# A change to a kernel

A Trainium2 kernel in raw Bass. Each change is traced through the code before it is run; then its result is given, and at the end why.

## The inputs

From the reference program:

~~~python
kernel_name = 'mk_conv_attn_hybrid_d2_conv_nchw96_f8f633'
~~~

The reference program's inputs, by name, type and shape:

~~~text
x: float32 [8, 96, 64, 64]
L0_conv_ln1_g: float32 [96]
L0_conv_ln1_b: float32 [96]
L0_conv_skip_scale: float32 [96]
L0_conv_ln2_g: float32 [96]
L0_conv_ln2_b: float32 [96]
L0_conv_skip_scale2: float32 [96]
L0_conv_in_proj_w: float32 [384, 96]
L0_conv_conv2d_w: float32 [192, 1, 3, 3]
L0_conv_conv2d_b: float32 [192]
L0_conv_x_proj_w: float32 [4, 38, 192]
L0_conv_dt_projs_w: float32 [4, 192, 6]
L0_conv_dt_projs_b: float32 [4, 192]
L0_conv_A_logs: float32 [768, 16]
L0_conv_Ds: float32 [768]
L0_conv_out_norm_g: float32 [192]
L0_conv_out_norm_b: float32 [192]
L0_conv_out_proj_w: float32 [96, 192]
L0_conv_cab_w1: float32 [32, 96, 3, 3]
L0_conv_cab_b1: float32 [32]
L0_conv_cab_w2: float32 [96, 32, 3, 3]
L0_conv_cab_b2: float32 [96]
L0_conv_ca_w1: float32 [3, 96, 1, 1]
L0_conv_ca_b1: float32 [3]
L0_conv_ca_w2: float32 [96, 3, 1, 1]
L0_conv_ca_b2: float32 [96]
L1_attn_Wqkv: float32 [96, 288]
L1_attn_bqkv: float32 [288]
L1_attn_Wff: float32 [96, 96]
L1_attn_bff: float32 [96]
L1_ffn_W1: float32 [384, 96]
L1_ffn_b1: float32 [384]
L1_ffn_W2: float32 [96, 384]
L1_ffn_b2: float32 [96]
~~~

## The kernel

This version passes the check below. Parts that the changes do not touch are left out, as marked.

~~~python
import concourse.bass as bass
import numpy as np
from concourse import mybir
from contextlib import ExitStack
from itertools import accumulate
F32 = mybir.dt.float32
BF16 = mybir.dt.bfloat16
F16 = mybir.dt.float16
F8 = mybir.dt.float8e5
ALU = mybir.AluOpType
ACT = mybir.ActivationFunctionType
AX_X = mybir.AxisListType.X
NB, C, H, W = 8, 96, 64, 64
L = H * W
DI = 2 * C
DA = 128
DR = DI - DA
NS = 16
RANK = 6
XR3 = 3 * (RANK + 2 * NS)
NDIR = 4
DT0, C_ROW, XROWS = 2 * NS, 4 * NS, 6 * NS
PIECE = DT0 + 2 * RANK
LATE = 16
GROUPS = 32
# ... lines 26 to 31 left out
CH = 512
NCH = L // CH
RPC = CH // W
# ... lines 35 to 41 left out
SLOTS = 2
# ... lines 43 to 49 left out
BY_DVE, BY_POOL, TURNED = "dbt"
# ... lines 51 to 55 left out
TRING = 2
# ... lines 57 to 89 left out
def build(nc, x, weights, phase_weights, setup_weights, out, gate_dram, gn_dram):
# ... lines 91 to 94 left out
    x3_col, post_col = pcols["w_x3"][0], pcols["cab1"][0]
# ... lines 96 to 125 left out
    def big(name, slot, parts=128):
# ... lines 127 to 135 left out
    def phase_col(t, name, p=128):
        first, shape = pcols[name]
        first -= post_col if first >= post_col else x3_col if first >= x3_col else 0
# ... lines 139 to 148 left out
    x_tok = at("x_tok", [128, GROUPS, C], F32, B2 + 1536)
    tok_stats = at("tok_stats", [128, GROUPS, 6], F32, C0 + 512)
    tok = {n: at("tok_" + n, [128, GROUPS], F32, C0 + 512 + 768 + 128 * i)
# ... lines 152 to 160 left out
    w_xp = at("w_xp", [128, 5, 128], F32, C0 + 512 + 25088)
    conv_diag = at("conv_diag", [128, PE_TAPS, 128], F32, C0 + 512 + 20480)
    rest = at("rest", [PIECE, SLOTS, CH], F32, C0 + 512)
    ua = big("ua", 0)
    ur = big("ur", KB16)
    parts = at("parts", [XR3, NDIR, L], BF16, 2 * KB16)
    HALF = KB16 // 2
    conv_acc = at("conv_acc", [128, SC], F32, 5 * KB16)
    conv_tap = at("conv_tap", [128, 2, CH], F32, 5 * KB16 + SC * 4)
    ur_rows = at("ur_rows", [128, L // 2], F32, 2 * KB16 + HALF)
    ur_cols = at("ur_cols", [DR, W, HH], F32, 3 * KB16 + HALF)
    xf_nat = big("xf_nat", B0, XROWS)
    xf_col = [at(f"xf_col{i}", [XROWS, L // 2], F32, o) for i, o in enumerate((C0 + 512 + 12288, 5 * KB16 + HALF))]
    hi, mid, low = ([at(f"{n}{i}", [PIECE, L], BF16, o) for i, o in enumerate(where)]
                    for n, where in (("hi", (B1, 4 * KB16)), ("mid", (B1 + HALF, 4 * KB16 + HALF)),
                                     ("low", (C0 + 512 + 4096, 5 * KB16))))
# ... lines 177 to 200 left out
    cpad = at("cpad", [C, H + 2, W], F32, B0)
    hs = at("hs", [C, H + 2, W], F32, B1)
# ... lines 203 to 206 left out
    post_w = at("post_w", [128, n_pcols - post_col], F32, C0 + 512 + 20480)
# ... lines 208 to 212 left out
    kv = at("kv", [128, GROUPS, 2 * C], F32, B0)
# ... lines 214 to 217 left out
    KB1 = CH * 2
    h16 = at("h16", [128, 2, MT, CH], F16, B0)
    h16b = at("h16b", [128, 2, MT, CH], F16, B0 + 6 * KB1)
    h8 = at("h8", [128, 2, MT, CH], F8, B0 + 12 * KB1)
    y16 = at("y16", [C, 2, CH], F16, B0 + 15 * KB1)
    y16b = at("y16b", [C, 2, CH], F16, B0 + 17 * KB1)
    q1 = at("q1", [C, 2, CH], F8, B0 + 19 * KB1)
    setup = at("setup", [128, n_scols], F32, 0)
    dt_r = at("dt_r", [XR3, 8, 128], F32, KB16)
    w_x3_sb = at("w_x3_sb", [128, post_col - x3_col], F32, 2 * KB16)
    w_x3_up = at("w_x3_up", [128, post_col - x3_col], F32, 3 * KB16)
    with ExitStack() as ctx:
        ps2 = [ctx.enter_context(nc.psum_tensor(f"ps{i}", [128, SC], F32)) for i in range(4)]
        ps = [[t[:, s * CH:(s + 1) * CH] for s in range(SLOTS)] for t in ps2]
        setup_names = """w_loaded setup_act setup_dve setup_pool""".split()
        prep_names = """w_in_loaded x_turned gn_scaled gn_ready ln1_unit unit_turned ln1_ready pads_zero xi_mm xi_out mix_mm xr_out za_mm za_out zr_out halo_mm
        gn_stored gates_ready gate_r_stored gate_a_stored conv_mm conv_taps u_ready conv_r conv_p conv_sum ur_ready
        ur_in ur_cols_in xp_mm xp_hi xp_out xp_rest xp_mid xp_low parts_zero bc_stored parts_in pre_mm delta_made delta_ready du_ready b_mm decayed dbu_ready
# ... lines 236 to 246 left out
        S = {n: ctx.enter_context(nc.semaphore(n)) for n in names}
# ... lines 248 to 250 left out
        def load_tok(sp, b, tok_in):
            for g in range(GROUPS):
                sp.dma_start(x_tok[:, g, :], xt[b * GROUPS + g]).then_inc(tok_in, 16)
# ... lines 254 to 263 left out
        def token_moments(dve):
            dve.wait_ge(S["tok_parts"], NCH)
            even, odd = tok_stats[:, :, 1], tok_stats[:, :, 4]
            dve.tensor_tensor(tok["apart"][:, :], even, odd, ALU.subtract).then_inc(S["tok_dve"], 1)
# ... lines 268 to 277 left out
        def group_mean(pe):
            pe.wait_ge(S["tok_dve"], 5)
            pe.matmul(gn_bank[:, 0:GROUPS], col("ones_di"), tok["mean"][:, :], start=True, stop=True)\
              .then_inc(S["tok_mean_mm"], 1)
        def group_second(dve):
            dve.wait_ge(S["tok_mean_mm"], 1)
            dve.tensor_scalar(tok["gmean"][:, :], gn_bank[:, 0:GROUPS], DI / 128, None, ALU.mult).then_inc(S["tok_dve"], 1)
            dve.wait_ge(S["tok_dve"], 7)
            dve.tensor_tensor(tok["off"][:, :], tok["mean"][:, :], tok["gmean"][:, :], ALU.subtract).then_inc(S["tok_dve"], 1)
# ... lines 287 to 290 left out
        def group_var(pe):
            pe.wait_ge(S["tok_dve"], 10)
            pe.matmul(gn_bank[:, GROUPS:2 * GROUPS], col("ones_di"), tok["second"][:, :], start=True, stop=True)\
              .then_inc(S["tok_var_mm"], 1)
        def group_root(act):
            act.wait_ge(S["tok_var_mm"], 1)
            act.activation(tok["scale"][:, :], gn_bank[:, GROUPS:2 * GROUPS], ACT.Ln, bias=col("eps"), scale=DI / 128)\
# ... lines 298 to 318 left out
               .then_inc(S["tok_dve"], 1)
        with nc.Block() as block:
            @block.sync
            def _(sp):
                sp.dma_start(wt[:, :], weights).then_inc(S["w_loaded"], 16)
# ... lines 324 to 344 stand in the diff
                group_second(dve)
                group_shift(dve)
                token_affine(dve)
                nc.vector.tensor_copy(conv_w[:, :], scol(setup, "conv_w"))
                low, up = col("ident")[:, 0:DR], col("ident")[:, DR:128]
                nc.vector.tensor_tensor(fold_w[:, 0:DR], low, up, ALU.add)
                nc.vector.tensor_tensor(fold_w[:, DR:128], low, up, ALU.add)
                for half in range(2):
                    nc.vector.tensor_copy(sel[:, :, half * 128:half * 128 + 128],
                                          scol(setup, "sel", XR3)[:, half, :].unsqueeze(2).broadcast_to([XR3, NS, 128]))
                src = scol(setup, "dt_w", XR3)
                nc.vector.tensor_copy(dt_w[:, 0, :, :], src).then_inc(S["setup_dve"], 1)
                dve.wait_ge(S["setup_dve"], 1)
                nc.vector.tensor_tensor(dt_r[:, :, :], src, dt_w[:, 0, :, :], ALU.subtract).then_inc(S["setup_dve"], 1)
# ... lines 359 to 361 left out
                nc.vector.tensor_tensor(dt_w[:, 2, :, :], dt_r[:, :, :], dt_w[:, 1, :, :], ALU.subtract)
# ... lines 363 to 372 left out
                nc.vector.tensor_copy(b2_q[:, :], b2_q8[:, :])
                dve.wait_ge(S["setup_act"], 1)
                nc.vector.tensor_scalar(a_neg[:, :, :], a_neg[:, :, :], -1.0, None, ALU.mult)
                dve.wait_ge(S["setup_pool"], 1)
                w3, w3_up = phase_col(w_x3_sb, "w_x3"), phase_col(w_x3_up, "w_x3")
# ... lines 378 to 384 stand in the diff
                                last = nc.vector.tensor_copy(w_xp[lo_p:hi_p, i, to:to + count],
                                                             from_[lo_p:hi_p, st, src, first:first + count])
# ... lines 387 to 393 stand in the diff
            def _(pool):
                pool.memset(w_xp[:, :, :], 0.0).then_inc(S["setup_pool"], 1)
        with nc.Block() as block:
            @block.sync
            def _(sp):
# ... lines 399 to 402 left out
        def sl(j):
            return slice(j * CH, (j + 1) * CH)
        def rows(j, by=0):
            return slice(j * RPC + by, j * RPC + by + RPC)
        def rc(ap):
            return ap.rearrange("p (r w) -> p r w", w=W)
# ... lines 409 to 416 left out
        def ln_sum(pe, j, src, ready, bank, freed, done):
            pe.wait_ge(ready, j + 1)
            wait_free(pe, freed, j)
            pe.matmul(bank[0:C, :], col("ones_c", C), src[0:C, sl(j)], start=True, stop=True).then_inc(done, 1)
        def ln_center(dve, j, src, bank, mean_mm, cen, centered):
            dve.wait_ge(mean_mm, j + 1)
            dve.tensor_tensor(cen[:, sl(j)], src[0:C, sl(j)], bank[0:C, :], ALU.subtract).then_inc(centered, 1)
# ... lines 424 to 426 left out
        def ln_root(act, j, bank, var_mm, root, logged, done, p=C):
# ... lines 428 to 434 left out
        def prep_a(img):
            bank = dict(zip(("turn0", "turn1", "unit0", "unit1", "za", "halo", "xi", "mix"), sum(ps, [])))
            with nc.Block() as block:
                @block.sync
                def _(sp):
                    for to, from_, count in ((0, 0, 128 + DR), (128 + DR, 384, DR), (128 + 2 * DR, 128, DR),
                                             (128 + 3 * DR, 256, 128)):
                        sp.dma_start(w_in_sb[:, to:to + count], phase_weights[:, from_:from_ + count])\
                          .then_inc(S["w_in_loaded"], 16)
                    sp.dma_start(w_xp[:, :, :].rearrange("p i c -> p (i c)"), xp_dram).then_inc(S["w_in_loaded"], 16)
# ... lines 445 to 454 left out
                def _(act):
# ... lines 456 to 466 left out
                    def z_out(j):
                        act.wait_ge(S["za_mm"], j + 1)
                        act.copy(gate_a[:, sl(j)], bank["za"]).then_inc(S["za_out"], 1)
                        act.wait_ge(S["mix_mm"], j + 1)
                        p = slice(DR, 128) if j < NCH // 2 else slice(0, DR)
                        act.copy(gate_r[p, sl(j % (NCH // 2))], bank["mix"][p, :]).then_inc(S["zr_out"], 1)
                    staggered((1, unit), (3, affine), (5, z_out))
                @block.vector
                def _(dve):
# ... lines 476 to 489 left out
                    def x_out(j):
# ... lines 491 to 493 left out
                        dve.tensor_copy(pad_a[:, rows(j, 1), 1:W + 1], rc(bank["xi"])).then_inc(S["xi_out"], 1)
                        dve.wait_ge(S["mix_mm"], j + 1)
                        p = slice(0, DR) if j < NCH // 2 else slice(DR, 128)
                        dve.tensor_copy(pad_r[p, rows(j % (NCH // 2), 1), 1:W + 1], rc(bank["mix"][p, :]))\
                           .then_inc(S["xr_out"], 1)
                        if j == NCH // 2:
                            dve.wait_ge(S["halo_mm"], 1)
                            dve.tensor_copy(pad_r[DR:128, 0, 1:W + 1], bank["halo"][DR:128, 0:W])
                            dve.tensor_copy(pad_r[0:DR, HH + 1, 1:W + 1], bank["halo"][0:DR, W:2 * W])
                    staggered((0, normalise), (4, x_out))
                @block.tensor
                def _(pe):
# ... lines 506 to 519 left out
                    def in_proj(j):
# ... lines 521 to 523 left out
                        low, up = w_in[:, 128:256], w_in[:, 128 + DR:256 + DR]
# ... lines 525 to 529 left out
                        pe.matmul(bank["mix"], low if j < NCH // 2 else up, cen1[:, sl(j)], start=True, stop=True)\
                          .then_inc(S["mix_mm"], 1)
                        if j == NCH // 2:
                            pe.matmul(bank["halo"][:, 0:W], up, cen1[:, j * CH - W:j * CH], start=True, stop=True)
                            pe.matmul(bank["halo"][:, W:2 * W], low, cen1[:, j * CH:j * CH + W], start=True, stop=True)\
# ... lines 535 to 539 left out
        def to_parts(eng, o, p, g, piece):
            return eng.dma_start(parts[(3 * o + p) * NS:(3 * o + p + 1) * NS, 2 * g, :],
                                 piece[o][NS * g:NS * g + NS, :])
        def to_parts_dt(eng, o, p, g, piece):
            return eng.dma_start(parts[6 * NS + p * RANK:6 * NS + (p + 1) * RANK, 2 * g + o, :],
                                 piece[o][DT0 + RANK * g:DT0 + RANK * g + RANK, :])
        def to_rows(eng, o, part, g, kind):
            row = NS * g if kind == 0 else C_ROW + NS * g
            if o == 0:
# ... lines 549 to 554 stand in the diff
            def conv_bank(i):
                return conv_ring[i % len(conv_ring)]
            with nc.Block() as block:
                @block.sync
                def _(sp):
# ... lines 560 to 566 left out
                    half_of = ur[DR:128, :].rearrange("p (w h) -> p w h", h=H)
                    sp.dma_start(half_of[:, :, 0:HH], ur_cols[:, :, :]).then_inc(S["ur_cols_in"], 16)
                    sp.dma_start(ur[0:DR, 0:L // 2], ur_rows[0:DR, :]).then_inc(S["ur_in"], 16)
                    sp.dma_start(ur[0:DR, L // 2:L], ur_rows[DR:128, :]).then_inc(S["ur_in"], 16)
                    sp.wait_ge(S["gates_ready"], NCH)
                    sp.dma_start(gate_dram[0:DA, L // 2:L], gate_a[:, L // 2:L]).then_inc(S["gate_a_stored"], 16)
                    sp.wait_ge(S["xp_hi"], NCH)
                    for g in range(2):
                        to_parts(sp, 0, 0, g, hi).then_inc(S["parts_in"], 16)
                        to_parts_dt(sp, 0, 0, g, hi).then_inc(S["parts_in"], 16)
                    sp.wait_ge(S["xp_out"], NCH)
                    for g in range(2):
                        for kind in range(2):
                            to_rows(sp, 0, 0, g, kind).then_inc(S["bc_stored"], 16)
                    sp.wait_ge(S["xp_mid"], NCH)
                    for g in range(2):
                        to_parts(sp, 0, 1, g, mid).then_inc(S["parts_in"], 16)
                        to_parts_dt(sp, 0, 1, g, mid).then_inc(S["parts_in"], 16)
                    sp.wait_ge(S["xp_low"], NCH)
# ... lines 586 to 597 stand in the diff
                    def tap_times(t):
                        tap = pad_r[:, t // 3:t // 3 + POOL_ROWS, t % 3:t % 3 + W]
                        pool.tensor_scalar(rc(conv_tap[:, t % 2, :] if t else conv_acc[:, 0:CH]), tap,
                                           col("conv_wr")[:, t:t + 1], None, ALU.mult).then_inc(S["conv_p"], 1)
                    tap_times(0)
                    tap_times(1)
                    for t in range(1, 9):
                        if t > 1:
                            pool.wait_ge(S["conv_sum"], t - 1)
                        if t < 8:
                            tap_times(t + 1)
# ... lines 609 to 619 stand in the diff
                        wait_free(pe, S["u_ready"], i, len(conv_ring))
                        for s in range(SLOTS):
                            j = i * SLOTS + s
                            for t in range(PE_TAPS):
                                mm = pe.matmul(conv_bank(i)[:, s * CH:(s + 1) * CH], conv_diag[:, t, :],
                                               pad_a[:, rows(j, t // 3), t % 3:t % 3 + W],
                                               start=(t == 0), stop=(t == PE_TAPS - 1))
                        mm.then_inc(S["conv_mm"], 1)
                    def project_a(i):
                        o, j = divmod(i, NCH)
                        if i >= 2 * SLOTS:
                            pe.wait_ge(S["xp_rest"], i - 2 * SLOTS + 1)
                            pe.wait_ge(S["xp_out"], i - 2 * SLOTS + 1)
                        out_ = xp_bank[i % (2 * SLOTS)]
                        if o == 0:
# ... lines 635 to 652 stand in the diff
                    pe.wait_ge(S["ur_ready"], 2)
                    for i in range(2 * SLOTS):
                        project_r(i)
                    for i in range(2 * SLOTS, 2 * NCH):
                        project_a(i)
                        project_r(i)
                @block.scalar
                def _(act):
                    def u_out(i):
                        act.wait_ge(S["conv_taps"], (9 - PE_TAPS) * (i + 1))
                        act.activation(ua[:, i * SC:(i + 1) * SC], conv_bank(i)[:, :], ACT.Silu,
# ... lines 664 to 669 left out
                    def ur_out(src, first, count):
                        bias = col("conv_b", 128, 1)
                        act.activation(ur_rows[:, first * W:(first + count) * W], src, ACT.Silu, bias=bias)
                        turned = ur_cols[:, :, :].rearrange("p w h -> p h w")[:, first:first + count, :]
                        act.activation(turned, rc(src[0:DR, :]), ACT.Silu, bias=bias[0:DR, :])
                        here = ur[DR:128, :].rearrange("p (w h) -> p h w", h=H)[:, HH + first:HH + first + count, :]
                        return act.activation(here, rc(src[DR:128, :]), ACT.Silu, bias=bias[DR:128, :])
# ... lines 677 to 689 left out
                    gates(NCH - 1)
                    u_out(3)
                    def take(i):
                        o, j = divmod(i, NCH)
# ... lines 694 to 711 stand in the diff
                        if before:
                            acc, first, last = rc(conv_acc[:, CH:SC]), POOL_ROWS, POOL_ROWS + OWN_ROWS
                        else:
                            acc, first, last = rc(ps2[2][:, :]), POOL_ROWS + OWN_ROWS, HH
                        tap = pad_r[:, first + t // 3:last + t // 3, t % 3:t % 3 + W]
                        weight = col("conv_wr")[:, t:t + 1]
                        if t == 0:
                            dve.tensor_scalar(acc, tap, weight, None, ALU.mult).then_inc(S["conv_r"], 1)
                        else:
                            dve.wait_ge(S["conv_r"], before + t)
                            dve.scalar_tensor_tensor(acc, tap, weight, acc, ALU.mult, ALU.add)\
                               .then_inc(S["conv_r"], 1)
                    def a_taps(i):
                        acc = rc(conv_bank(i)[:, :])
                        for k, t in enumerate(range(PE_TAPS, 9)):
                            first = i * SLOTS * RPC + t // 3
                            tap = pad_a[:, first:first + SLOTS * RPC, t % 3:t % 3 + W]
# ... lines 729 to 743 left out
                    a_taps(3)
                    def remainder(i):
                        o, j = divmod(i, NCH)
                        dve.wait_ge(S["xp_hi"], i + 1)
# ... lines 748 to 760 stand in the diff
                        if i > 0:
                            lowest(i - 1)
        def scan():
            pb, pc, py = ps2[0:2], ps2[2], ps2[3]
            def chunk_at(T, c):
                return c if T < 3 else NSC - 1 - c
            def span(first, n):
                return slice(first, first + n)
            def chunk(t, T, at):
                if T % 3 == 1:
                    return t[:, :].rearrange("p (h w) -> p w h", w=W)[:, span(at * (SC // H), SC // H), :]
                return t[:, span(at * SC, SC)]
            def like(t, T):
                return t.rearrange("p (w h) -> p w h", h=H) if T % 3 == 1 else t
            def part_cols(at, k, q, own=slice(0, XR3)):
                return parts[own, k, span(at * SC + q * CH, CH)]
# ... lines 777 to 803 left out
            with nc.Block() as block:
                @block.sync
                def _(sp):
# ... lines 807 to 815 left out
                    def steps(T, c, previous, following):
                        g = c + T * NSC
                        at = chunk_at(T, c)
                        if T == 0 and following[0] == 1:
                            sp.wait_ge(S["bc_stored"], 12 * 16)
# ... lines 821 to 830 left out
                    def late(i):
                        if i < 4:
                            to_rows(sp, 1, 1, i // 2, i % 2).then_inc(S["bc_stored"], 16)
                        else:
                            p = (i - 4) // 4
                            which = to_parts if i % 2 == 0 else to_parts_dt
                            which(sp, 1, p, i // 2 % 2, (hi, mid, low)[p]).then_inc(S["parts_in"], 16)
                    def spread_b(T, at, g, n):
# ... lines 839 to 844 stand in the diff
                @block.tensor
                def _(pe):
                    pe.sem_inc(S["summed"], CREDIT)
                    def spread(T, at, bank, n):
                        first = (0, 128, 64)[T % 3]
                        own = slice(0, 3 * NS) if T == 0 else slice(0, XR3)
                        for q in range(2):
                            mm = pe.matmul(bank[:, q * CH:(q + 1) * CH], sel[own, n, first:first + 128],
                                           part_cols(at, 2 * (T // 3), q, own), start=True, stop=True)
                        return mm
                    def pre_dt(T, at):
                        ways = [(2 * (T // 3) + T % 3,) * 2] if T % 3 < 2 else \
                            [(2 * (T // 3) + h, 4 + 2 * (T // 3) + h) for h in range(2)]
                        own = slice(6 * NS, XR3) if T == 0 else slice(0, XR3)
                        for q in range(2):
                            for i, (k, w) in enumerate(ways):
                                for p in range(3):
                                    mm = pe.matmul(pc[:, q * CH:(q + 1) * CH], dt_w[own, p, w, :],
# ... lines 863 to 865 left out
                    def turn_b(T, at, g):
                        pe.wait_ge(S["delta_ready"], g + 1)
                        own = slice(0, 3 * NS) if T == 0 else slice(0, XR3)
                        first, count = orders(T)[0] * 128, len(orders(T))
                        for j in range(BLOCKS):
                            block_cols = parts[own, 2 * (T // 3), span(at * SC + j * 128, 128)]
                            to = 16 * j
                            for few in TURNS[T % 3]:
                                states = sel[own, few, first:first + 128 * count:128]
                                columns = len(range(NS)[few]) * count
                                out_ = pc[:, to:to + columns].rearrange("p (i o) -> p i o", o=count)
                                mm = pe.matmul(out_, block_cols, states, start=True, stop=True)
# ... lines 878 to 885 left out
                    def turn_back(g, n):
                        pe.wait_ge(S["dbut_made"], so_far(TURNED, g, n))
                        src = dbu_t[so_far(TURNED, g, n) % TRING]
                        for j in range(BLOCKS):
                            mm = pe.transpose(pb[n % 2][:, j * 128:(j + 1) * 128], src[:, j, :], col("ident"))
                        mm.then_inc(S["turned"], 1)
                    def add_up(g, n):
# ... lines 893 to 898 left out
                        for q in range(2):
                            mm = pe.matmul(py[:, q * CH:(q + 1) * CH], col("ident"),
                                           state[:, slot(g, n), q * CH:(q + 1) * CH],
                                           start=(n == 0), stop=(n == NS - 1))
                        mm.then_inc(S["summed"], 1)
                    def add_y(T, at):
                        old = (ua, None, ur, ya, None, yr)[T]
                        for q in range(2):
                            o = py[:, q * CH:(q + 1) * CH]
                            if T % 3 == 1:
                                by_col = ya[:, :].rearrange("p (h w) -> p w h", w=W)[:, rows(2 * at + q), :]
                                pe.matmul(rc(o), col("ident"), by_col, start=False, stop=False)
# ... lines 911 to 913 left out
                    def steps(T, c, previous, following):
                        g = c + T * NSC
                        at = chunk_at(T, c)
                        for n in range(NS):
# ... lines 918 to 931 left out
                                turn_b(0, 0, 0)
                            if g == 0 and n == 1:
                                turn_du(0)
                            if n == PRE_AT and following:
                                next_at = chunk_at(*following)
# ... lines 937 to 942 stand in the diff
                            if n == DUT_AT and following:
                                turn_du(g + 1)
                    pre_dt(0, 0)
                    each_chunk(steps)
                    for n in range(SUMS_AT[0][0], NS):
                        add_up(6 * NSC - 1, n)
                @block.scalar
                def _(act):
                    for q in ("carried", "y_taken"):
                        act.sem_inc(S[q], CREDIT)
                    def take_y(T, at, g):
                        if g == 0:
                            act.wait_ge(S["parts_in"], 24 * 16)
                            act.wait_ge(S["bc_stored"], 12 * 16)
                        act.wait_ge(S["summed"], (g + 1) * NS + CREDIT)
                        if T == 5:
                            act.copy(y5[0:DR, span(at * SC, SC)], py[0:DR, :])
                            by_row = y5[DR:128, :].rearrange("p (h w) -> p h w", w=W)
                            last = act.copy(by_row[:, :, span(at * (SC // H), SC // H)],
                                            py[DR:128, :].rearrange("p (w h) -> p h w", h=H))
                        else:
                            last = act.copy(chunk(yr if T == 2 else ya, T, at), like(py[:, :], T))
                        last.then_inc(S["y_taken"], 1)
                    def carry_on(T, g, n):
                        last = SC - 1 if T < 3 else 0
                        act.wait_ge(S["scanned"], g * NS + n + 1 + CREDIT)
                        act.copy(carry[:, n:n + 1], state[:, slot(g, n), last:last + 1]).then_inc(S["carried"], 1)
# ... lines 970 to 975 left out
                    def delta_out(g):
                        act.wait_ge(S["du_ready"], g + 1)
                        act.wait_ge(S["decayed"], max(g - 1, 0) * NS)
                        act.copy(delta[:, g % 2, :], pc[:, :]).then_inc(S["delta_ready"], 1)
                    def b_out(T, g):
                        count = turned_columns(T)
                        act.wait_ge(S["bt_mm"], g + 1)
                        act.copy(b_t[:, g % 2, :, 0:count],
                                 pc[:, 0:16 * BLOCKS].rearrange("p (j i) -> p j i", i=16)[:, :, 0:count])\
                           .then_inc(S["bt_out"], 1)
                    def du_out(g):
# ... lines 987 to 989 left out
                        act.copy(du_t[:, :, :], pc[:, :].rearrange("p (j d) -> p j d", d=128))\
                           .then_inc(S["dut_out"], 1)
                    def times_b(T, g, n, half):
                        turn = so_far(TURNED, g, n)
                        if half == 0:
# ... lines 995 to 1000 left out
                        for j in range(half * BLOCKS // 2, (half + 1) * BLOCKS // 2):
                            for o in range(count):
                                i = turned_states(T).index(n) * count + o
                                part = slice(o * wide, (o + 1) * wide)
                                last = act.activation(dbu_t[turn % TRING][:, j, part], du_t[:, j, part], ACT.Copy,
                                                      scale=b_t[:, g % 2, j, i:i + 1])
                        if half == 1:
                            last.then_inc(S["dbut_made"], 1)
                    def turned_products(T, g, at_step, ahead):
                        for n, halves in TURN_AT[T % 3].items():
                            for half, when in enumerate(halves):
                                if when == at_step and (when > n) == ahead and made(g, n) == TURNED:
                                    times_b(T, g, n, half)
# ... lines 1014 to 1048 left out
                def _(dve):
                    dve.sem_inc(S["scanned"], CREDIT)
                    def u_of(T, at):
                        return chunk(ur if T % 3 == 2 else ua, T, at)
# ... lines 1053 to 1060 left out
                    def steps(T, c, previous, following):
                        g = c + T * NSC
                        after = (following[0], chunk_at(*following)) if following else None
                        way = slice(None, None, 1 if T < 3 else -1)
# ... lines 1065 to 1094 left out
                        dve.wait_ge(S["carried"], (6 * NSC - 1) * NS + n + 1 + CREDIT)
                        dve.wait_ge(S[f"c_in_{n % CRING}"], c_landed(5, NSC - 1, n))
                        here = state[:, slot(6 * NSC - 1, n), :]
                        dve.tensor_tensor(here, here, c_sb[:, n % CRING, :], ALU.mult).then_inc(S["tail_weighted"], 1)
                @block.gpsimd
# ... lines 1100 to 1105 stand in the diff
                        pool.wait_ge(S["b_in_0"], b_landed(g, n))
                        if before:
                            h, m = [x for x in order_of if made(*x) == BY_POOL][before - 1]
                            pool.wait_ge(S["scanned"], h * NS + m + 1 + CREDIT)
# ... lines 1110 to 1123 left out
        def post(img, b):
# ... lines 1125 to 1130 left out
            with nc.Block() as block:
                @block.sync
                def _(sp):
                    for part, here in ((slice(0, FIRST * CH), "back_first"), (slice(FIRST * CH, L), "back_in")):
# ... lines 1135 to 1137 left out
                    sp.dma_start(post_w[:, :], phase_weights[:, post_col:n_pcols]).then_inc(S["back_in"], 16)
# ... lines 1139 to 1144 left out
                    for i in range(STORES):
                        sp.wait_ge(S["y_ready"], NCH // STORES * (i + 1))
                        part = slice(i * L // STORES, (i + 1) * L // STORES)
                        sp.dma_start(img(ov)[:, part], x3[:, part])\
                          .then_inc(S["stored" if i < STORES - 1 else "last_stored"], 16)
                    if b + 1 < NB:
                        sp.wait_ge(S["x_tok_in"], 16 * GROUPS)
                @block.tensor
                def _(pe):
# ... lines 1154 to 1172 left out
                    def cab1(j):
# ... lines 1174 to 1180 left out
                        for t in range(3):
                            mm = pe.matmul(bank[f"cab1_{j % 2}"][0:C, :], phase_col(post_w, "cab1", C)[:, t, :],
                                           cpad[:, rows(j, t), :], start=(t == 0), stop=(t == 2))
# ... lines 1184 to 1191 left out
                    def cab2(j):
# ... lines 1193 to 1197 left out
                        for t in range(3):
                            mm = pe.matmul(bank[f"cab2_{j % 2}"][0:C, :], phase_col(post_w, "cab2", C)[:, t, :],
                                           hs[:, rows(j, t), :], start=(t == 0), stop=(t == 2))
# ... lines 1201 to 1229 left out
                    def kv_sum(j):
                        pe.wait_ge(S["kv_copied"], 2 * j + 2)
                        for t in range(4 * j, 4 * j + 4):
                            mm = pe.matmul(bank["kvt"][0:C, 0:C], kv[:, t, C:2 * C], kv[:, t, 0:C],
                                           start=(t == 0), stop=(t == GROUPS - 1))
# ... lines 1235 to 1287 left out
                def _(act):
                    ln_exp_tables(act)
                    def yr_copy(j):
                        act.wait_ge(S["yr_mm"], j + 1)
                        act.copy(yrc[:, sl(j)], bank[f"yr{j % 2}"][0:DR, :]).then_inc(S["yr_copied"], 1)
# ... lines 1293 to 1296 left out
                    def ln2_affine(j):
                        act.wait_ge(S["ln2_unit"], j + 1)
                        act.activation(cpad[:, rows(j, 1), :], rc(cen2[:, sl(j)]), ACT.Identity,
                                       bias=col("ln2", C, 1), scale=col("ln2", C, 0)).then_inc(S["ln2_ready"], 1)
                    def gelu(j):
# ... lines 1302 to 1304 left out
                        for i in range(3):
                            dst, src = (slice(1, W), slice(0, W - 1)) if i == 0 else \
# ... lines 1307 to 1349 left out
                    act.copy(m_sb[:, :], bank["m"][0:C, 0:C]).then_inc(S["m_out"], 1)
                    def half(j):
                        if j >= 2:
                            act.wait_ge(S["h_biased"], j - 1)
                        for m in range(MT):
                            act.wait_ge(S["h_mm"], j * MT + m + 1)
                            act.copy(h16[:, j % 2, m, :], bank[f"h{m}"]).then_inc(S["h_half"], 1)
                    def y_half(j):
# ... lines 1358 to 1360 left out
                        act.copy(y16[:, j % 2, :], bank["y"][0:C, :]).then_inc(S["y_half"], 1)
# ... lines 1362 to 1368 left out
                def _(pool):
                    for j in range(NCH):
# ... lines 1371 to 1373 left out
                        if j == 4:
                            pool.wait_ge(S["gated"], 1)
                            pool.memset(cpad[:, 0:1, :], 0.0).then_inc(S["cpad_zero"], 1)
                            pool.memset(cpad[:, H + 1:H + 2, :], 0.0).then_inc(S["cpad_zero"], 1)
# ... lines 1378 to 1388 left out
                def _(dve):
# ... lines 1390 to 1397 left out
                        dve.scalar_tensor_tensor(ya[:, sl(j)], ya[:, sl(j)], col("on")[:, 0, 0:1], rs[:, sl(j)],
                                                 ALU.mult, ALU.mult).then_inc(S["on_unit"], 1)
                        dve.scalar_tensor_tensor(yrc[:, sl(j)], yrc[:, sl(j)], col("on", DR)[:, 1, 0:1],
                                                 rs[0:DR, sl(j)], ALU.mult, ALU.mult).then_inc(S["on_unit"], 1)
# ... lines 1402 to 1407 left out
                        dve.scalar_tensor_tensor(ya[:, sl(j)], ya[:, sl(j)], col("on")[:, 0, 1:2], gate_a2[:, sl(j)],
                                                 ALU.add, ALU.mult)
                        dve.wait_ge(S["on_unit"], 2 * j + 2)
                        dve.scalar_tensor_tensor(yrc[:, sl(j)], yrc[:, sl(j)], col("on", DR)[:, 1, 1:2],
                                                 gate_r2[:, sl(j)], ALU.add, ALU.mult).then_inc(S["gated"], 1)
# ... lines 1413 to 1421 left out
                    def sides(j):
# ... lines 1423 to 1426 left out
                        for i in range(3):
                            dst, src = (slice(1, W), slice(0, W - 1)) if i == 0 else \
# ... lines 1429 to 1432 left out
                    def hidden_sum(j):
# ... lines 1434 to 1438 left out
                        if j == NCH - 1:
                            dve.tensor_reduce(small[0:C, 29:30], hs[:, H, :], AX_X, ALU.add).then_inc(S["pooled"], 1)
# ... lines 1441 to 1444 left out
                            for to, row in ((17, 29), (18, 28)):
                                dve.tensor_tensor(small[0:C, to:to + 1], small[0:C, 16:17], small[0:C, row:row + 1],
                                                  ALU.subtract).then_inc(S["pooled"], 1)
                    def next_part(j):
                        if b + 1 < NB:
                            if j == 0:
                                dve.wait_ge(S["x_tok_in"], 16 * GROUPS)
# ... lines 1452 to 1523 left out
def pack(inputs):
# ... lines 1525 to 1553 left out
    for k in range(NDIR):
        half = slice(DR * (k % 2), DR * (k % 2) + DR)
# ... lines 1556 to 1575 left out
    on = _np.zeros((128, 2, 2), _np.float32)
# ... lines 1577 to 1634 left out
~~~

## The check

Each version is built for the chip and then run in the instruction-level simulator with its race detector on. The run must end, and the outputs must be finite and agree with the reference within bounds. A version can fail by a data race, a semaphore race, a deadlock, NaN or inf, wrong values, a read of memory that it has not written, or a refusal by the build. The simulator fills memory that was never written with NaN and refuses most reads of bytes that still belong to an earlier tile.

## Change 1, to the kernel above

~~~diff
--- before.py
+++ after.py
@@ -324,21 +324,22 @@
                 sp.dma_start(setup[:, :], setup_weights).then_inc(S["w_loaded"], 16)
                 sp.dma_start(w_x3_sb[:, :], phase_weights[:, x3_col:post_col]).then_inc(S["w_loaded"], 16)
                 sp.dma_start(w_x3_up[DR:128, :], phase_weights[0:DR, x3_col:post_col]).then_inc(S["w_loaded"], 16)
+                sp.dma_start(w_x3_up[0:DR, :], phase_weights[DR:128, x3_col:post_col]).then_inc(S["w_loaded"], 16)
                 load_tok(sp, 0, S["w_loaded"])
-                sp.wait_ge(S["w_loaded"], 64 + 16 * GROUPS)
+                sp.wait_ge(S["w_loaded"], 80 + 16 * GROUPS)
                 sp.wait_ge(S["setup_dve"], 7)
                 sp.dma_start(xp_dram, w_xp[:, :, :].rearrange("p i c -> p (i c)")).then_inc(S["w_loaded"], 16)
-                sp.wait_ge(S["w_loaded"], 80 + 16 * GROUPS)
+                sp.wait_ge(S["w_loaded"], 96 + 16 * GROUPS)
             @block.scalar
             def _(act):
-                act.wait_ge(S["w_loaded"], 64 + 16 * GROUPS)
+                act.wait_ge(S["w_loaded"], 80 + 16 * GROUPS)
                 ln_exp_tables(act)
                 group_root(act)
                 token_root(act)
                 nc.scalar.activation(a_neg[:, :, :], scol(setup, "a_log"), ACT.Exp).then_inc(S["setup_act"], 1)
             @block.vector
             def _(dve):
-                dve.wait_ge(S["w_loaded"], 64 + 16 * GROUPS)
+                dve.wait_ge(S["w_loaded"], 80 + 16 * GROUPS)
                 for j in range(NCH):
                     token_part(dve, j)
                 token_moments(dve)
@@ -378,7 +379,8 @@
                 for g in range(2):
                     for order in range(2):
                         places = ((w3, order, order, 0, 128), (w3, 2 + order, 2, DR * order, DR * order + DR))
-                        for from_, i, src, lo_p, hi_p in places + (((w3_up, 4, 2, DR, 128),) if order == 0 else ()):
+                        other_half = (w3_up, 4, 2, DR, 128) if order == 0 else (w3_up, 3, 2, 0, DR)
+                        for from_, i, src, lo_p, hi_p in places + (other_half,):
                             for to, st, first, count in ((NS * g, 2 * g, 3 * NS * order, NS),
                                                          (C_ROW + NS * g, 2 * g + 1, 3 * NS * order, NS),
                                                          (DT0 + RANK * g, 2 * g + order, 6 * NS, RANK)):
@@ -387,7 +389,7 @@
                 last.then_inc(S["setup_dve"], 1)
             @block.tensor
             def _(pe):
-                pe.wait_ge(S["w_loaded"], 64 + 16 * GROUPS)
+                pe.wait_ge(S["w_loaded"], 80 + 16 * GROUPS)
                 group_mean(pe)
                 group_var(pe)
             @block.gpsimd
@@ -549,6 +551,14 @@
                 return eng.dma_start(bc_dram[2 * g + kind, 0], xf_nat[row:row + NS, :])
             return eng.dma_start(bc_dram[2 * g + kind, 1, :, part * (L // 2):(part + 1) * (L // 2)],
                                  xf_col[part][row:row + NS, :])
+        def turned_rows(t, j):
+            return t.rearrange("p (w h) -> p w h", h=H)[:, :, RPC * j:RPC * j + RPC]
+        def wh(t):
+            return t.rearrange("p (w h) -> p w h", h=RPC)
+        def piece_of(t, o, j):
+            return t[o][:, sl(j)] if o == 0 else turned_rows(t[o][:, :], j)
+        def in_order(t, o):
+            return t if o == 0 else wh(t)
         def prep_b():
             xp_bank = [ps[2 + i // SLOTS][i % SLOTS] for i in range(2 * SLOTS)]
             conv_ring = (ps2[0], ps2[1], ps2[3])
@@ -586,12 +596,14 @@
                     for g in range(2):
                         to_parts(sp, 0, 2, g, low).then_inc(S["parts_in"], 16)
                         to_parts_dt(sp, 0, 2, g, low).then_inc(S["parts_in"], 16)
-                    sp.wait_ge(S["xp_out"], NCH + NCH // 2)
+                    sp.wait_ge(S["bc_stored"], 4 * 16)
+                    sp.wait_ge(S["xp_out"], 2 * NCH)
                     for g in range(2):
                         for kind in range(2):
                             to_rows(sp, 1, 0, g, kind).then_inc(S["bc_stored"], 16)
                     sp.wait_ge(S["gate_a_stored"], 32)
-                    sp.wait_ge(S["bc_stored"], 8 * 16)
+                    sp.wait_ge(S["ur_cols_in"], 16)
+                    sp.wait_ge(S["ur_in"], 32)
                     sp.wait_ge(S["parts_in"], 12 * 16)
                 @block.gpsimd
                 def _(pool):
@@ -609,11 +621,12 @@
                         pool.wait_ge(S["conv_p"], t + 1)
                         pool.tensor_tensor(conv_acc[:, 0:CH], conv_acc[:, 0:CH], conv_tap[:, t % 2, :], ALU.add)\
                             .then_inc(S["conv_sum"], 1)
-                    pool.wait_ge(S["ur_cols_in"], 16)
-                    pool.wait_ge(S["ur_in"], 32)
-                    pool.wait_ge(S["xp_mm"], NCH)
-                    for k in (1, 3):
-                        pool.memset(parts[0:6 * NS, k, :], 0.0).then_inc(S["parts_zero"], 1)
+                    def middle(i):
+                        o, j = divmod(i, NCH)
+                        pool.wait_ge(S["xp_rest"], i + 1)
+                        pool.tensor_copy(piece_of(mid, o, j), in_order(rest[:, i % SLOTS, :], o)).then_inc(S["xp_mid"], 1)
+                    for i in range(2 * NCH):
+                        middle(i)
                 @block.tensor
                 def _(pe):
                     for i in range(NCH // SLOTS):
@@ -635,18 +648,19 @@
                             pe.wait_ge(S["u_ready"], max(j // SLOTS + 1, 3 if i >= SLOTS else 0))
                             pe.matmul(out_, w_xp[:, 0, :], ua[:, sl(j)], start=True, stop=False)
                         else:
-                            by_col = ua[:, :].rearrange("p (h w) -> p w h", w=W)[:, rows(j), :]
-                            pe.matmul(rc(out_), w_xp[:, 1, :], by_col, start=True, stop=False)
+                            pe.matmul(out_.rearrange("p (w h) -> p h w", h=RPC), w_xp[:, 1, :], rc(ua[:, sl(j)]),
+                                      start=True, stop=False)
                     def project_r(i):
                         o, j = divmod(i, NCH)
-                        if i == NCH:
-                            pe.wait_ge(S["ur_cols_in"], 16)
+                        out_ = xp_bank[i % (2 * SLOTS)]
                         if o == 0:
-                            weight, src = w_xp[:, 2 if j < NCH // 2 else 4, :], ur_rows[:, sl(j % (NCH // 2))]
+                            pe.matmul(out_, w_xp[:, 2 if j < NCH // 2 else 4, :], ur_rows[:, sl(j % (NCH // 2))],
+                                      start=False, stop=True).then_inc(S["xp_mm"], 1)
                         else:
-                            weight, src = w_xp[DR:128, 3, :], ur[DR:128, sl(j)]
-                        pe.matmul(xp_bank[i % (2 * SLOTS)], weight, src, start=False, stop=True)\
-                          .then_inc(S["xp_mm"], 1)
+                            half = slice(0, DR) if j < NCH // 2 else slice(DR, 128)
+                            pe.matmul(out_.rearrange("p (w h) -> p h w", h=RPC), w_xp[half, 3, :],
+                                      rc(ur_rows[half, sl(j % (NCH // 2))]),
+                                      start=False, stop=True).then_inc(S["xp_mm"], 1)
                     pe.wait_ge(S["ur_ready"], 1)
                     for i in range(2 * SLOTS):
                         project_a(i)
@@ -694,18 +708,16 @@
                         if i == NCH:
                             act.wait_ge(S["gate_r_stored"], 32)
                         act.wait_ge(S["xp_mm"], i + 1)
-                        act.copy(hi[o][:, sl(j)], xp_bank[i % (2 * SLOTS)][0:PIECE, :]).then_inc(S["xp_hi"], 1)
-                        xf = xf_nat[:, sl(j)] if o == 0 else xf_col[j // 4][:, sl(j % 4)]
-                        act.copy(xf, xp_bank[i % (2 * SLOTS)][0:XROWS, :]).then_inc(S["xp_out"], 1)
-                    def middle(i):
-                        o, j = divmod(i, NCH)
-                        act.wait_ge(S["xp_rest"], i + 1)
-                        act.copy(mid[o][:, sl(j)], rest[:, i % SLOTS, :]).then_inc(S["xp_mid"], 1)
-                    for i in range(2 * NCH + 1):
-                        if i < 2 * NCH:
-                            take(i)
-                        if i > 0:
-                            middle(i - 1)
+                        bank = xp_bank[i % (2 * SLOTS)]
+                        act.copy(piece_of(hi, o, j), in_order(bank[0:PIECE, :], o)).then_inc(S["xp_hi"], 1)
+                        if o == 0:
+                            act.copy(xf_nat[:, sl(j)], bank[0:XROWS, :]).then_inc(S["xp_out"], 1)
+                        else:
+                            act.copy(turned_rows(xf_col[0][:, :], j), wh(bank[0:XROWS, 0:CH // 2]))
+                            act.copy(turned_rows(xf_col[1][:, :], j), wh(bank[0:XROWS, CH // 2:CH]))\
+                               .then_inc(S["xp_out"], 1)
+                    for i in range(2 * NCH):
+                        take(i)
                 @block.vector
                 def _(dve):
                     def r_tap(t, before=0):
@@ -748,13 +760,13 @@
                         dve.wait_ge(S["xp_out"], i + 1)
                         if i >= SLOTS:
                             dve.wait_ge(S["xp_low"], i - SLOTS + 1)
-                        dve.tensor_tensor(rest[:, i % SLOTS, :], xp_bank[i % (2 * SLOTS)][0:PIECE, :],
-                                          hi[o][:, sl(j)], ALU.subtract).then_inc(S["xp_rest"], 1)
+                        dve.tensor_tensor(in_order(rest[:, i % SLOTS, :], o), in_order(xp_bank[i % (2 * SLOTS)][0:PIECE, :], o),
+                                          piece_of(hi, o, j), ALU.subtract).then_inc(S["xp_rest"], 1)
                     def lowest(i):
                         o, j = divmod(i, NCH)
                         dve.wait_ge(S["xp_mid"], i + 1)
-                        dve.tensor_tensor(low[o][:, sl(j)], rest[:, i % SLOTS, :], mid[o][:, sl(j)], ALU.subtract)\
-                           .then_inc(S["xp_low"], 1)
+                        dve.tensor_tensor(piece_of(low, o, j), in_order(rest[:, i % SLOTS, :], o), piece_of(mid, o, j),
+                                          ALU.subtract).then_inc(S["xp_low"], 1)
                     for i in range(2 * NCH + 1):
                         if i < 2 * NCH:
                             remainder(i)
@@ -839,6 +851,7 @@
                         if made(g, n) == BY_POOL:
                             sp.wait_ge(S["dbu_pooled"], so_far(BY_POOL, g, n) - 1 + CREDIT)
                             spread_row(T, at, 0, n, b_sb[:, :], "b_in_0")
+                    sp.wait_ge(S["bc_stored"], 8 * 16)
                     for n in range(B_AHEAD):
                         spread_b(0, 0, 0, n)
                     each_chunk(steps)
@@ -937,6 +950,7 @@
                                 pe.wait_ge(S["dut_out"], g + 1)
                                 if g == NSC - 1:
                                     pe.wait_ge(S["parts_in"], 24 * 16)
+                                    pe.wait_ge(S["parts_zero"], 2)
                                 pre_dt(following[0], next_at)
                             if n == BT_AT and following:
                                 turn_b(following[0], chunk_at(*following), g + 1)
@@ -1100,6 +1114,8 @@
                 def _(pool):
                     pool.sem_inc(S["weighted"], CREDIT)
                     pool.sem_inc(S["dbu_pooled"], CREDIT)
+                    for k in (1, 3):
+                        pool.memset(parts[0:6 * NS, k, :], 0.0).then_inc(S["parts_zero"], 1)
                     def times_b(g, n):
                         before = so_far(BY_POOL, g, n) - 1
                         pool.wait_ge(S["du_ready"], g + 1)
~~~

### Trace

1. The diff in order.
- Setup sync: one more DMA fills `w_x3_up[0:DR, :]`; the `w_loaded` counts go 64→80 and 80→96, also in scalar, vector and tensor.
- Setup vector: `other_half` adds a source for `w_xp[0:DR, 3, :]`.
- New helpers `turned_rows`, `wh`, `piece_of`, `in_order`.
- prep_b sync: waits on `bc_stored` 64, `xp_out` 16, `ur_cols_in`, `ur_in`; the final `bc_stored` 128 wait leaves.
- prep_b pool: the `parts` memsets leave; `middle` arrives from scalar.
- PE: column-order projection reads `ua` and `ur_rows` by row chunk and writes PSUM permuted.
- Scalar and vector: hi, mid, low, rest and xf_col accessed by the new views.
- Scan: sync waits `bc_stored` 128, PE waits `parts_zero` 2, pool does the memsets.

2. Setup counts. The DMAs before `load_tok` are `wt`, `setup`, `w_x3_sb` and two for `w_x3_up`: 5×16 = 80. With 32 groups the wait is 80+512, and the `xp_dram` store makes 96+512. All four printed waiters moved together, so none meets its count with the new DMA outstanding.

3. Does `w_xp[0:DR, 3]` get the right weights? The new DMA takes `phase_weights[DR:128]` into partitions 0..63. The order 1 place is `(w3, 3, 2, DR, 128)`, the same rows with src 2. `(w_x3_up, 3, 2, 0, DR)` copies partition to partition with the same `first` and `count`. The two halves of index 3 therefore hold the same 64 rows, after the pool memset that `setup_pool` orders. `last` still carries the one increment. The lower half is new non-zero data, but the matmuls read index 3 only through `w_xp[half, 3, :]`.

4. PE shapes, CH=512, W=64, RPC=8. `out_.rearrange("p (w h) -> p h w", h=RPC)` is [128, 8, 64] with steps 1 and 8; `rc(ua[:, sl(j)])` is [128, 8, 64]. All 512 columns of one bank are named, so the `start=True` matmul covers every column which the second one accumulates onto. For i=8, j=0 the half is 0:64 and `ur_rows[0:64, 0:512]` holds rows 0..7. For i=12, j=4 the half is 64:128, columns 0..511. The passing line `ur[0:DR, L // 2:L] <- ur_rows[DR:128, :]` shows that these partitions hold rows 32 onward. For i=15, columns 1536..2047 are rows 56..63. Operand and weight share start partition 0 or 64, legal row positions.

5. Two row tiles in one bank? The Trainium skill says that writes of different row tiles of one tiling mode into one bank must not overlap. Within one bank the pair is a full-K matmul, then a 64-row one, the form which the old 3-index product had. Between uses of one bank, `project_a` waits `xp_rest` and `xp_out` for i-3, and a 0:64 product at i=11 and a 64:128 product at i=12 lie in different banks (3 and 0).

6. Is `ur_rows` alive until i=15? It starts at 2.5·KB16 and takes 8192 bytes. `parts` has 8192 bytes per k from 2·KB16, so k=1 is exactly `ur_rows` and k=3 exactly `ur_cols`. In prep_b, `to_parts` writes k=2g, and `to_parts_dt` with o=0 writes k=2g: only 0 and 2. The memsets of 1 and 3 are gone from this block. Nothing printed overwrites `ur_rows` early. PE waited `ur_ready` 2 before i=4, and all of `u_ready` by i=7.

7. Views downstream. `turned_rows(hi[1])` is [44, 64, 8] and `wh(bank)` is [44, 64, 8]. Position w·64+8j+h is the old column order. For `xf_col`, half the bank, 256 columns, is [96, 32, 8] against [96, 32, 8] of a 2048-wide row, so w 0..31 go to part 0 and the rest to part 1. All 16 chunks are needed before a row is complete: `sp.wait_ge(S["xp_out"], 2 * NCH)` says so. The increment sits on the second of two copies, and the Trainium skill calls the ScalarE queue strict FIFO.

8. Does the earlier write of `xf_col[1]` (i=8 rather than 12) hit something live? `act.wait_ge(S["gate_r_stored"], 32)` at i==NCH comes before either, and no other act wait stood between 8 and 12. `low[1]` overlaps `conv_acc`/`conv_tap`, unchanged and behind `ur_ready`.

9. `middle` on pool: `rest` and `mid` are both SBUF, legal for GpSimd. It waits `xp_rest` i+1. Reuse of a rest slot: `remainder(i)` waits `xp_low` i-1, `lowest(i-2)` waited `xp_mid` i-1, so pool has read the slot. For i=0, DVE remainder(0), pool middle(0), remainder(1), lowest(0) proceed; for i=15 lowest(15) waits 16, which pool reaches. Scalar's take needs only `xp_mm`. No cycle. `mid[0]` at B1+HALF is written after act's take(0), which follows `u_out(3)`, so the conv taps are finished.

10. Memsets in scan. Partitions 0..95 of k=1,3; late `to_parts_dt` with o=1 writes rows 96..113 of those k, `to_parts` k=0,2. Disjoint. T=0 reads k=0 only. T=1 reads k=1 with all 114 rows, first by `pre_dt` at g=NSC-1, behind `parts_zero` 2. T=2 and later come after on PE. The old contents are released: SP waits `ur_in` 32 and `ur_cols_in` 16 before the block ends, and PE's reads precede the block end. `parts_zero` is listed beside `parts_in`, which scan already increments and waits on.

11. `bc_stored`. In prep, 4 natural stores, then a wait for 64, then 4 column stores; in scan a wait for 128 comes before `late` adds four more. Each threshold has one set of increments. `xf_nat` at B0 is thus free at the end of prep.

12. Is `xf_col[0]` overwritten while its four stores fly? It occupies C0+12800..C0+20992. The block no longer waits for them; only SP does, before `spread_b`. A buffer filled by `spread_b` is closed by that wait. A buffer written early by scalar, vector or PE chains without `b_in` (`delta`, `du_t`, `b_t`) would race if it lay there. The scan layout is among lines 177 to 200, left out. `xf_col[1]` is protected by `take_y`'s 192 wait. This stays open, and the placement just before `spread_b` fits an overlap with a b buffer.

13. Weighing. Counts, weights, views, PSUM pairs and the `parts` overlay all close on printed lines. The riskiest new access is the memset of k=1 over `ur_rows`, closed by the SP waits for `ur_in` and the block end, with PE's `parts_zero` wait on the reading side. The one residue is the unprinted overlay of `xf_col[0]`, which would appear as a data race. The forecast is a pass with that reservation.

Verdict before the run: it passes the check (chance of passing: 70 in 100).

### Result

The version passed the check. It also gave the right result on a Trainium2 chip.

## Why change 1 passed

A near version failed with a semaphore race:

~~~text
SemaphoreRace: SP (I-855) waits for semaphore $140 bc_stored >= 64, which can be met by SP (I-832) (incremented it to 16), SP (I-833) (incremented it to 32), SP (I-834) (incremented it to 48), SP (I-835) (incremented it to 64) and also by SP (I-847) (incremented it to 80), SP (I-848) (incremented it to 96), SP (I-849) (incremented it to 112), SP (I-850) (incremented it to 128): on hardware the wait may pass after either.
~~~

From that version to this one:

~~~diff
--- before.py
+++ after.py
@@ -597,4 +597,5 @@
                         to_parts(sp, 0, 2, g, low).then_inc(S["parts_in"], 16)
                         to_parts_dt(sp, 0, 2, g, low).then_inc(S["parts_in"], 16)
+                    sp.wait_ge(S["bc_stored"], 4 * 16)
                     sp.wait_ge(S["xp_out"], 2 * NCH)
                     for g in range(2):
@@ -604,5 +605,4 @@
                     sp.wait_ge(S["ur_cols_in"], 16)
                     sp.wait_ge(S["ur_in"], 32)
-                    sp.wait_ge(S["bc_stored"], 4 * 16)
                     sp.wait_ge(S["parts_in"], 12 * 16)
                 @block.gpsimd
~~~

The result most easily breaks at `bc_stored`, which twelve DMAs share, each adding 16. In prep, SP issues four `to_rows(sp, 0, 0, g, kind)` stores, then four `to_rows(sp, 1, 0, g, kind)`. The added `sp.wait_ge(S["bc_stored"], 4 * 16)` stands before the second four, so when it is tested only the first four can have counted. The next wait, 8 * 16, is in scan on SP before `each_chunk(steps)` and so before `late` can add; 12 * 16 is the full total.

In the near version the same 64 wait stood after the second four. The message names that pair of groups: I-855 waits for 64, which I-832 to I-835 can meet, and also I-847 to I-850. The near diff moves only this line.

The deciding rule is in the message, and the DMA page agrees: DMAs finish independently, and two in flight on one semaphore can fill each other's count. In the kernel before the change a single final wait in prep asked for 8 * 16, all eight stores issued, so no subset could meet it.

The trace in hindsight. Step 11 decided it: "then a wait for 64, then 4 column stores" and "Each threshold has one set of increments" are the order that the near version broke.

False in step 8: "no other act wait stood between 8 and 12". The old scalar loop waited on `xp_mm` in every `take` and on `xp_rest` in every `middle`. False in step 9: "Scalar's take needs only `xp_mm`"; at i == NCH it also waits for `gate_r_stored` 32. False in step 7: "All 16 chunks are needed before a row is complete". Only the eight column chunks, i = 8 to 15, fill a row of `xf_col`; 16 is the count that `xp_out` has reached by then. False in step 12: "only SP does". ACT's `take_y` at g == 0 waits for `bc_stored` 12 * 16, a total that includes those four stores. None of these changes the outcome.

Step 12 left the overlay of `xf_col[0]` open on left-out lines, and its "fits an overlap with a b buffer" is a guess. The pass shows no race there in the simulator; the layout itself remains unprinted.

To carry over. When a change moves or splits a wait on a semaphore that several DMAs share, and no earlier wait already covers its count, list every increment that can have been issued, by any engine, when that wait passes: the threshold must equal their full total, or each increment that it leaves out must be ordered after the wait or after the increments that it counts.
